# A change to a kernel

A Trainium2 kernel in raw Bass. Each change is traced through the code before it is run; then its result is given, and at the end why.

## The inputs

From the reference program:

~~~python
kernel_name = 'mk_gps_d1_gnn_r8_a39a78'
~~~

The reference program's inputs, by name, type and shape:

~~~text
x: float32 [6250, 256]
src: int32 [100000]
dst: int32 [100000]
L0_gnn_W: float32 [256, 256]
L0_gnn_conv_bias: float32 [256]
L0_gnn_ln_weight: float32 [256]
L0_gnn_ln_bias: float32 [256]
L0_gnn_prelu_a: float32 [1]
L0_mix_t: float32 [4]
L0_mix_w_qkv: float32 [256, 384]
L0_mix_mem_kv: float32 [2, 4, 32, 4]
L0_mix_w_out: float32 [128, 256]
L0_mix_b_out: float32 [256]
L0_mix_g_out: float32 [256]
L0_mix_g_pre: float32 [256]
L0_ffn_gamma: float32 [256]
L0_ffn_beta: float32 [256]
L0_ffn_Wr: float32 [256, 8]
L0_ffn_br: float32 [8]
L0_ffn_W1: float32 [8, 256, 512]
L0_ffn_b1: float32 [8, 512]
L0_ffn_W2: float32 [8, 512, 256]
L0_ffn_b2: float32 [8, 256]
~~~

## The kernel

This version passes the check below. Parts that the changes do not touch are left out, as marked.

~~~python
import concourse.bass as bass
from concourse import mybir
from contextlib import ExitStack
f32, i32, bf16 = mybir.dt.float32, mybir.dt.int32, mybir.dt.bfloat16
ALU, ACT, AX = mybir.AluOpType, mybir.ActivationFunctionType, mybir.AxisListType
P = 128
N, E, D = 6250, 100000, 256
NX, HID, EPS = 8, 512, 1e-5
HEADS, DH, MEM = 4, 32, 4
KC = D // P
HC = HID // P
T = -(-N // P)
TAIL = N - (T - 1) * P
NP = T * P
GC = 4
GE = GC * P
NG = -(-E // GE)
GH = NG // 2
WIN = 96
# ... lines 20 to 22 left out
ACCW = (N // WIN + 1) * WIN + 16
assert ACCW >= N + WIN and NG == 2 * GH and NG == 4 * T and NC % (2 * OHC) == 0 and T % 4 == 1
PADNODE = 8191
SW = -(-N // WIN)
# ... lines 27 to 32 stand in the diff
W1ROW = KC * HID + HC
# ... lines 34 to 41 stand in the diff
        def semaphore(phase, name):
            phase.append(nc.alloc_semaphore(name))
            return phase[-1]
# ... lines 45 to 48 left out
        R2 = sb("R2", [P, KC * NP])
        R3 = sb("R3", [P, KC * ACCW])
        RG = sb("RG", [P, 4 * W1ROW])
# ... lines 52 to 55 left out
        y_all = R2[:, :].rearrange("p (t f) -> p t f", f=D)
        acc = R3[:, :].rearrange("p (k n) -> p k n", k=KC)
        grows = RG[:, 0:16 * D].rearrange("p (s f) -> p s f", f=D)
# ... lines 59 to 61 left out
        idxb = sb("idxb", [P, 2, 16], i32)
# ... lines 63 to 68 left out
        iwin = sb("iwin", [P, P])
        valid = sb("valid", [P, 1])
# ... lines 71 to 102 left out
        slot = sb("slot", [P, 4, D])
        slotb = sb("slotb", [P, 2, D])
# ... lines 105 to 109 left out
        S_t = sb("S_t", [P, 2, GC, WIN])
        ps = [ctx.enter_context(nc.psum_tensor(f"ps{i}", [P, 512], f32)) for i in range(8)]
# ... lines 112 to 116 left out
            def done(self, ins):
                self.n = self.n + 1
                ins.then_inc(self.s, 1)
                self.eng.wait_ge(self.s, self.n)
# ... lines 121 to 127 left out
        dTi = R3[:, 7000:7000 + NC].bitcast(i32)
        hiI = R3[:, 7800:7800 + NC].bitcast(i32)
        loI = R3[:, 8600:8600 + NC].bitcast(i32)
        hiB = R3[:, 9400:9400 + NC // 2].bitcast(bf16)
        loB = R3[:, 9800:9800 + NC // 2].bitcast(bf16)
        iox = RG[:, 0:P * OHC // 2].bitcast(bf16).rearrange("p (j c) -> p j c", c=OHC)
        ohlo = [RG[:, 1000 + 1300 * k:1000 + 1300 * k + P * OHC // 2].bitcast(bf16)
                .rearrange("p (j c) -> p j c", c=OHC) for k in range(2)]
# ... lines 136 to 142 stand in the diff
        LASTG = E - (NG - 1) * GE
        phase = []
# ... lines 145 to 151 stand in the diff
            dv = semaphore(phase, "p_dve_order")
            pl = semaphore(phase, "p_pool_order")
# ... lines 154 to 165 left out
            zt_ps = semaphore(phase, "p_zT_psum")
            zt_ok = semaphore(phase, "p_zT_copied")
# ... lines 168 to 188 stand in the diff
                        sp.dma_start(table[bass.ds((i * UN + u) * P, P), :], slot[:, u, :]).then_inc(tw[u], 16)
                sp.wait_ge(z_ok, T)
# ... lines 191 to 197 stand in the diff
                    (wqkv[:, :, :], a_wqkv.rearrange("(k p) n -> p k n", p=P)),
                    (gw[:, :, :], a_gw.rearrange("(k p) n -> p k n", p=P)),
# ... lines 200 to 204 left out
                    (bout[:, :], a_bout.unsqueeze(0).to_broadcast([P, D])),
                    (gout[:, :], a_gout.unsqueeze(0).to_broadcast([P, D])),
                    (cbias[:, :], a_cb.unsqueeze(0).to_broadcast([P, D])),
                    (lnw[:, :], a_lnw.unsqueeze(0).to_broadcast([P, D])),
# ... lines 209 to 238 left out
            def _(pool):
                n = 0
                def step(ins):
                    nonlocal n
                    n += 1
                    ins.then_inc(pl, 1)
                    pool.wait_ge(pl, n)
                step(nc.gpsimd.memset(ident[:, :], 0.0))
                step(nc.gpsimd.affine_select(out=ident[:, :], in_=ident[:, :], compare_op=ALU.not_equal, fill=1.0,
                                             base=0, pattern=[[-1, P]], channel_multiplier=1))
# ... lines 249 to 255 left out
                step(nc.gpsimd.affine_select(out=tri[:, :], in_=ones[:, :], compare_op=ALU.is_gt, fill=0.0,
                                             base=0, pattern=[[1, P]], channel_multiplier=-1))
                step(nc.gpsimd.affine_select(out=valid[:, :], in_=ones[:, 0:1], compare_op=ALU.is_gt, fill=0.0,
                                             base=TAIL, pattern=[[0, 1]], channel_multiplier=-1))
# ... lines 260 to 265 left out
                nc.gpsimd.memset(acc[:, :, N:ACCW], 0.0).then_inc(pl, 1)
                nc.gpsimd.tensor_copy(acc[:, :, 0:N], zT[:, :, 0:N]).then_inc(pl, 1)
                pool.wait_ge(pl, n + 2)
            @block.tensor
            def _(pe):
# ... lines 271 to 294 left out
                nc.tensor.matmul(ps[7][:, 0:T], zeroB, zeroB[:, 0:T], start=False, stop=True).then_inc(deg_ok, 1)
                def flip(t, u):
                    pe.wait_ge(z_ok, t + 1)
                    pe.wait_ge(zt_ok, t + 1)
                    for k in range(KC):
                        last = nc.tensor.transpose(ps[u % 2][:, k * P:(k + 1) * P], slot[:, u, k * P:(k + 1) * P],
                                                   ident[:, :])
                    last.then_inc(zt_ps, 1)
                with nc.tensor.Fori(0, U) as i:
                    for u in range(UN):
                        flip(i * UN + u, u)
# ... lines 306 to 312 stand in the diff
                nc.vector.memset(dstrel[:, NG, :], -1.0)
                nc.vector.memset(zeroB, 0.0).then_inc(oh_ok, 1)
# ... lines 315 to 319 left out
                ch.done(nc.vector.tensor_reduce(cols[h, 0:2], dstf[h, :, :], AX.X, ALU.min))
# ... lines 321 to 347 left out
                with nc.vector.Fori(0, OHB // 2) as i:
                    for k in range(2):
# ... lines 350 to 354 left out
                        nc.vector.tensor_tensor(ohhi[k], hi.to_broadcast([P, T, OHC]), iox[:, 0:T, :],
                                                ALU.is_equal).then_inc(oh_ok, 1)
                for k in range(7):
                    v.wait_ge(x_in[k], 16 * (2 if k == 6 else 1))
# ... lines 359 to 398 left out
                def keep(t, u):
                    v.wait_ge(zt_ps, t + 1)
                    nc.vector.tensor_copy(zT[:, :, bass.ds(t * P, P)],
                                          ps[u % 2][:, 0:D].rearrange("p (k n) -> p k n", k=KC)).then_inc(zt_ok, 1)
# ... lines 403 to 408 left out
                nc.vector.tensor_copy(zT[:, :, (T - 1) * P:T * P],
                                      ps[0][:, 0:D].rearrange("p (k n) -> p k n", k=KC)).then_inc(zt_ok, 1)
# ... lines 411 to 421 left out
        phase = []
        with nc.Block() as block:
            got = [semaphore(phase, f"a_rows{k}") for k in range(16)]
            idx_ok = semaphore(phase, "a_indices")
            turns = semaphore(phase, "a_turns")
# ... lines 427 to 452 left out
            def _(pool):
                flat = srci[:, 0:NG, :].rearrange("p g c -> p (g c)")
                def turn(first, half, count):
                    pool.wait_ge(pe_done, first + 1)
                    nc.gpsimd.tensor_copy(idxb[:, half, :], flat[:, bass.ds(first * 4, 16)]).then_inc(idx_ok, 1)
                    pool.wait_ge(idx_ok, count)
                    pool.sem_inc(turns, 1)
                    for s in range(16):
                        if s % 4 == 0 and s:
                            pool.wait_ge(pe_done, first + (s // 4 + 1))
                            pool.sem_inc(turns, 1)
                        nc.gpsimd.indirect_dma_start(
                            out=grows[:, s, :], out_offset=None, in_=table,
                            in_offset=bass.IndirectOffsetOnAxis(ap=idxb[:, half, s:s + 1], axis=0),
                        ).then_inc(got[s], 16)
                with nc.gpsimd.Fori(0, NG // 8) as i:
                    for half in range(2):
                        turn(i * 8 + 4 * half, half, i * 2 + (half + 1))
                turn(NG - 4, 0, NG // 4)
            @block.tensor
            def _(pe):
                pe.sem_inc(pe_done, 4)
                def aggregate(g, r, turn):
                    pe.wait_ge(s_ok, g + 1)
                    pe.wait_ge(acc_ok, g + 1)
                    for h in range(KC):
                        for c in range(GC):
                            if h == 0:
                                pe.wait_ge(got[4 * r + c], turn * 16 + 16)
# ... lines 482 to 554 left out
            def _(act):
# ... lines 556 to 571 left out
                act.activation(emk, mk[:, :], ACT.Exp, bias=negM).then_inc(mem_ok, 1)
# ... lines 573 to 608 left out
            def _(v):
# ... lines 610 to 614 left out
                def onehots(g, r):
                    v.wait_ge(pe_done, g + 3)
                    nc.vector.tensor_tensor(
                        S_t[:, r % 2, :, :],
                        dstrel[:, bass.ds(g, 1), :].rearrange("p g c -> p (g c)").unsqueeze(2).to_broadcast([P, GC, WIN]),
                        iwin[:, 0:WIN].unsqueeze(1).to_broadcast([P, GC, WIN]), ALU.is_equal).then_inc(s_ok, 1)
# ... lines 621 to 683 left out
                def query_norm(t, u, link):
                    v.wait_ge(q_ev, t + 1)
                    q, top, tot = qsl[:, u, :], small[:, 8:12], small[:, 12:16]
# ... lines 687 to 692 left out
                    nc.vector.tensor_tensor(heads(ksl[:, u, :]), heads(q),
                                            tot.unsqueeze(2).to_broadcast([P, HEADS, DH]), ALU.mult).then_inc(q_n, 1)
# ... lines 695 to 709 left out
        phase = []
        with nc.Block() as block:
            rows_in = [semaphore(phase, f"s_rows{k}") for k in range(GC)]
            idx_ok = semaphore(phase, "s_indices")
            turns = semaphore(phase, "s_turns")
# ... lines 715 to 720 left out
            def _(pool):
                flag = nc.gpsimd.value_load(flag_i[0:1, 0:1], min_val=0, max_val=1)
                with nc.gpsimd.If(flag > 0):
                    with nc.gpsimd.Fori(0, NG) as g:
                        pool.wait_ge(sum_ok, g * SW + 1)
                        nc.gpsimd.tensor_copy(idxb[:, 0, 0:GC], srci[:, bass.ds(g, 1), :].rearrange("p g c -> p (g c)"))\
                            .then_inc(idx_ok, 1)
                        pool.wait_ge(idx_ok, g + 1)
                        pool.sem_inc(turns, 1)
                        for c in range(GC):
                            nc.gpsimd.indirect_dma_start(
                                out=grows[:, c, :], out_offset=None, in_=table,
                                in_offset=bass.IndirectOffsetOnAxis(ap=idxb[:, 0, c:c + 1], axis=0),
                            ).then_inc(rows_in[c], 16)
                        for c in range(GC):
                            pool.wait_ge(rows_in[c], g * 16 + 16)
            @block.tensor
            def _(pe):
                flag = nc.tensor.value_load(flag_i[0:1, 0:1], min_val=0, max_val=1)
                with nc.tensor.If(flag > 0):
                    with nc.tensor.Fori(0, NG) as g:
                        for c in range(GC):
                            pe.wait_ge(rows_in[c], g * 16 + 16)
                        for c in range(GC):
                            pe.wait_ge(rows_in[c], g * 16 + 16)
                        pe.sem_inc(turns, 1)
                        with nc.tensor.Fori(0, SW) as w:
                            pe.wait_ge(hot_ok, g * SW + w + 1)
                            for h in range(KC):
                                for c in range(GC):
                                    last = nc.tensor.matmul(window(2)[:, h, :], grows[:, c, h * P:(h + 1) * P],
                                                            S_t[:, 0, c, :], start=c == 0, stop=c == GC - 1)
                            last.then_inc(prod_ok, 1)
            @block.vector
            def _(v):
                v.sem_inc(sum_ok, 1)
                flag = nc.vector.value_load(flag_i[0:1, 0:1], min_val=0, max_val=1)
                with nc.vector.If(flag > 0):
                    with nc.vector.Fori(0, NG) as g:
# ... lines 760 to 762 left out
                        v.sem_inc(turns, 1)
                        with nc.vector.Fori(0, SW) as w:
                            nc.vector.tensor_tensor(S_t[:, 0, :, :], dcur.unsqueeze(2).to_broadcast([P, GC, WIN]),
                                                    iwin[:, 0:WIN].unsqueeze(1).to_broadcast([P, GC, WIN]),
                                                    ALU.is_equal).then_inc(hot_ok, 1)
# ... lines 768 to 778 left out
        phase = []
        with nc.Block() as block:
# ... lines 781 to 784 left out
            xb_ok = semaphore(phase, "c_x_plus_norm")
# ... lines 786 to 793 left out
            def _(sp):
                def x_tile(t, u, rows=P):
                    sp.wait_ge(res_ok, t + 1)
                    src_ = a_x[bass.ds(t * P, P), :] if rows == P else a_x[(T - 1) * P:N, :]
                    sp.dma_start(grows[0:rows, u, :], src_).then_inc(xs_in[u], 16)
                with nc.sync.Fori(0, U) as i:
                    for u in range(UN):
                        x_tile(i * UN + u, u)
                x_tile(T - 1, 0, TAIL)
            @block.scalar
            def _(act):
                act.wait_ge(root_in, 1)
                act.activation(sa[:, :], sc[:, :], ACT.Sqrt).then_inc(root_ok, 1)
                def tile(t, u, turn):
                    act.wait_ge(pr_ok, t + 1)
                    act.activation(slot[:, u, :].rearrange("p (k n) -> p k n", k=KC), acc[:, :, bass.ds(t * P, P)],
                                   ACT.Copy).then_inc(at_ok, 1)
                    act.wait_ge(xs_in[u], turn * 16 + 16)
                    act.activation(grows[:, u, :], grows[:, u, :], ACT.Identity, scale=x1s[:, bass.ds(t, 1)],
                                   bias=x1b[:, bass.ds(t, 1)]).then_inc(xb_ok, 1)
                with nc.scalar.Fori(0, U) as i:
                    for u in range(UN):
                        tile(i * UN + u, u, i)
                tile(T - 1, 0, U)
                act.wait_ge(root_in, 2)
                act.activation(small[:, 30:31], small[:, 31:32], ACT.Sqrt).then_inc(root_ok, 1)
            @block.tensor
            def _(pe):
                pe.sem_inc(pr_ok, 4)
                def tile(t, u):
                    pe.wait_ge(at_ok, t + 1)
                    pe.wait_ge(y_ok, t + 1)
                    for k in range(KC):
                        last = nc.tensor.matmul(ps[u % 2][:, 0:D], slot[:, u, k * P:(k + 1) * P], gw[:, k, :],
                                                start=k == 0, stop=k == KC - 1)
                    last.then_inc(pr_ok, 1)
                with nc.tensor.Fori(0, U) as i:
                    for u in range(UN):
                        tile(i * UN + u, u)
                tile(T - 1, 0)
                for n in range(2):
                    pe.wait_ge(part, n + 1)
                    nc.tensor.matmul(ps[2][:, n:n + 1], ones[:, :], small[:, 24 + n:25 + n], start=True,
                                     stop=True).then_inc(whole, 1)
            @block.gpsimd
            def _(pool):
                pool.sem_inc(res_ok, 4)
                def tile(t, u):
                    pool.wait_ge(xb_ok, t + 1)
                    pool.wait_ge(on_ok, t + 1)
                    row = o_all[:, bass.ds(t, 1), :].rearrange("p a f -> p (a f)")
                    nc.gpsimd.tensor_tensor(row, row, grows[:, u, :], ALU.add).then_inc(res_ok, 1)
                with nc.gpsimd.Fori(0, U) as i:
                    for u in range(UN):
                        tile(i * UN + u, u)
                tile(T - 1, 0)
            @block.vector
            def _(v):
# ... lines 852 to 916 left out
        L, M1, M2, MM, LA, LB, LC, LD = (lanes(k) for k in range(8))
        rt = R3[:, room + 8 * T * NX:]
        top, sec, w1c, w2c = rt[:, 0:T], rt[:, T:2 * T], x1s, x1b
        r8, eb = rt[:, 2 * T:2 * T + NX], rt[:, 2 * T + NX:2 * T + 2 * NX]
# ... lines 921 to 930 stand in the diff
            y1 = semaphore(phase, "r_scaled")
            y2 = semaphore(phase, "r_shifted")
# ... lines 933 to 940 left out
            n_ok = semaphore(phase, "r_n_ready")
            keep = [semaphore(phase, f"r_n_kept{k}") for k in range(4)]
# ... lines 943 to 946 left out
            ex_in = semaphore(phase, "r_exp_in")
            ex_ok = semaphore(phase, "r_exp_done")
# ... lines 949 to 966 stand in the diff
                def negative(t, u):
                    act.wait_ge(y2, t + 1)
                    act.activation(slotb[:, u % 2, :], slot[:, 2 + u % 2, :], ACT.Relu, scale=-1.0).then_inc(ng_ok, 1)
                with nc.scalar.Fori(0, U) as i:
# ... lines 971 to 977 left out
                def norm(t, u, turn):
                    act.wait_ge(keep[u], turn * 16)
                    act.wait_ge(f_ps, t + 1)
                    act.activation(slot[:, u, :], o_all[:, bass.ds(t, 1), :].rearrange("p a f -> p (a f)"),
                                   ACT.Identity, scale=zs_s[:, bass.ds(t, 1)],
                                   bias=zs_b[:, bass.ds(t, 1)]).then_inc(n_ok, 1)
# ... lines 984 to 987 left out
                norm(T - 1, 0, U)
                act.wait_ge(ex_in, 1)
                act.activation(w2c[:, :], sec, ACT.Exp).then_inc(ex_ok, 1)
            @block.gpsimd
            def _(pool):
                def residual(t, u):
                    pool.wait_ge(y2, t + 1)
                    row = o_all[:, bass.ds(t, 1), :].rearrange("p a f -> p (a f)")
                    nc.gpsimd.tensor_tensor(row, row, slot[:, 2 + u % 2, :], ALU.add).then_inc(xa_ok, 1)
                with nc.gpsimd.Fori(0, U) as i:
# ... lines 998 to 1013 stand in the diff
                    pe.wait_ge(n_ok, t + 1)
                    pe.wait_ge(f_ok, t + 1)
                    for k in range(KC):
                        last = nc.tensor.transpose(ps[u % 2][:, k * P:(k + 1) * P], slot[:, u, k * P:(k + 1) * P],
                                                   ident[:, :])
                    last.then_inc(f_ps, 1)
                def logits(t, u):
                    pe.wait_ge(f_ok, t + 3)
                    pe.wait_ge(l_ok, t + 1)
                    for k in range(KC):
                        last = nc.tensor.matmul(ps[2 + u % 2][:, 0:NX], uT[u % 2][:, k * P:(k + 1) * P], wr[:, k, :],
# ... lines 1025 to 1027 left out
                with nc.tensor.Fori(0, U) as i:
                    for u in range(UN):
                        flip(i * UN + (u + 1), (u + 1) % UN)
                        logits(i * UN + u, u)
                logits(T - 1, 0)
                pe.wait_ge(hot, 1)
# ... lines 1034 to 1041 stand in the diff
                def scale_shift(t, u):
                    nc.vector.tensor_tensor(slot[:, u % 2, :], y_all[:, bass.ds(t, 1), :].rearrange("p a f -> p (a f)"),
                                            aw, ALU.mult).then_inc(y1, 1)
                    v.wait_ge(y1, t + 1)
                    if not (isinstance(t, int) and t < 2):
                        v.wait_ge(xa_ok, t - 1)
                    nc.vector.tensor_tensor(slot[:, 2 + u % 2, :], slot[:, u % 2, :], bw, ALU.add).then_inc(y2, 1)
                def finish(t, u):
# ... lines 1050 to 1052 left out
                    nc.vector.scalar_tensor_tensor(row, slotb[:, u % 2, :], a1, row, ALU.mult, ALU.add).then_inc(x_ok, 1)
# ... lines 1054 to 1089 left out
                def widen(t, u):
                    v.wait_ge(f_ps, t + 5)
                    for k in range(KC):
                        last = nc.vector.tensor_scalar(uT[u % 2][:, k * P:(k + 1) * P], ps[u % 2][:, k * P:(k + 1) * P],
                                                       gamma[:, k:k + 1], beta[:, k:k + 1], ALU.mult, ALU.add)
                    last.then_inc(f_ok, 1)
                def collect(t, u):
                    v.wait_ge(l_ps, t + 1)
                    nc.vector.tensor_tensor(L[:, bass.ds(t, 1), :].rearrange("p a f -> p (a f)"),
                                            ps[2 + u % 2][:, 0:NX], brr[:, :], ALU.add).then_inc(l_ok, 1)
# ... lines 1100 to 1138 left out
                ch.done(nc.vector.tensor_scalar(mask[:, 0:T], iwin[:, 0:T], float(P), None, ALU.mult))
                ev = LD.rearrange("p t e -> p (t e)").rearrange("p (e t) -> p e t", e=NX)
                ch.done(nc.vector.tensor_tensor(ev, cnt.unsqueeze(2).to_broadcast([P, NX, T]),
                                                mask[:, 0:T].unsqueeze(1).to_broadcast([P, NX, T]), ALU.is_gt))
                ch.done(nc.vector.tensor_reduce(tl, ev, AX.X, ALU.add))
                ch.done(nc.vector.tensor_copy(cumt, tl))
                for e in range(1, NX):
                    ch.done(nc.vector.tensor_tensor(cumt[:, e:e + 1], cumt[:, e:e + 1], cumt[:, e - 1:e], ALU.add))
                ch.done(nc.vector.tensor_tensor(eb, cumt, tl, ALU.subtract))
                ch.done(nc.vector.tensor_scalar(eb, eb, float(P), None, ALU.mult))
# ... lines 1149 to 1165 stand in the diff
        yr = R2[:, 4 * D:8 * D].rearrange("p (s f) -> p s f", s=4)
        ur = R2[:, 8 * D:10 * D].rearrange("p (s k n) -> p s k n", s=2, k=KC)
        hr = R2[:, 10 * D:10 * D + 2 * HID].rearrange("p (s h n) -> p s h n", s=2, h=HC)
        b2s = R2[:, 16 * D:16 * D + NX * D].rearrange("p (e f) -> p e f", e=NX)
        phase = []
        with nc.Block() as block:
            b2_in = semaphore(phase, "e_b2_in")
            x_in = [semaphore(phase, f"e_x{k}") for k in range(4)]
            w_in = [semaphore(phase, f"e_w{k}") for k in range(4)]
            xt_ps = semaphore(phase, "e_xT_psum")
            u_ok = semaphore(phase, "e_xT_ready")
            h_ps = semaphore(phase, "e_h_psum")
            h_ok = semaphore(phase, "e_gelu")
# ... lines 1179 to 1184 stand in the diff
            def _(sp):
                sp.dma_start(R2[:, 16 * D:16 * D + NX * D], a_b2.unsqueeze(0).to_broadcast([P, NX * D])).then_inc(b2_in, 16)
# ... lines 1187 to 1193 stand in the diff
                with nc.sync.Fori(0, LOOPS) as i:
                    for u in range(4):
# ... lines 1196 to 1202 stand in the diff
                pe.sem_inc(u_ok, 2)
                pe.sem_inc(y_ps, 2)
                def flip(t, s, turn):
                    pe.wait_ge(x_in[s], turn * 16 + 16)
                    pe.wait_ge(u_ok, t + 1)
                    for k in range(KC):
                        last = nc.tensor.transpose(psX[s % 2][:, k * P:(k + 1) * P], xr[:, s, k * P:(k + 1) * P],
                                                   ident[:, :])
                    last.then_inc(xt_ps, 1)
                def hidden(t, s, turn):
                    pe.wait_ge(w_in[s], turn * 16 + 16)
                    pe.wait_ge(u_ok, t + 3)
# ... lines 1215 to 1221 left out
                def rows(t, s):
# ... lines 1223 to 1240 left out
            def _(act):
                act.sem_inc(h_ok, 4)
                def gelu(t, s):
                    act.wait_ge(h_ps, t + 1)
                    act.wait_ge(y_ps, t + 1)
                    for h in range(HC):
                        last = act.activation(hr[:, s % 2, h, :], psH[s % 2][:, h * P:(h + 1) * P], ACT.Gelu,
                                              bias=w1r[:, s, KC * HID + h:KC * HID + h + 1])
                    last.then_inc(h_ok, 1)
                gelu(0, 0)
                with nc.scalar.Fori(0, LOOPS) as i:
                    for u in range(4):
                        gelu(i * 4 + (u + 1), (u + 1) % 4)
            @block.vector
            def _(v):
                v.sem_inc(y_ok, 2)
                def widen(t, s):
                    v.wait_ge(xt_ps, t + 1)
                    for k in range(KC):
                        last = nc.vector.tensor_scalar(ur[:, s % 2, k, :], psX[s % 2][:, k * P:(k + 1) * P],
                                                       gamma[:, k:k + 1], beta[:, k:k + 1], ALU.mult, ALU.add)
                    last.then_inc(u_ok, 1)
# ... lines 1263 to 1352 stand in the diff
    import numpy as np
    import concourse.bacc as bacc
# ... lines 1355 to 1378 left out
~~~

## The check

Each version is built for the chip and then run in the instruction-level simulator with its race detector on. The run must end, and the outputs must be finite and agree with the reference within bounds. A version can fail by a data race, a semaphore race, a deadlock, NaN or inf, wrong values, a read of memory that it has not written, or a refusal by the build. The simulator fills memory that was never written with NaN and refuses most reads of bytes that still belong to an earlier tile.

## Change 1, to the kernel above

~~~diff
--- before.py
+++ after.py
@@ -27,6 +27,8 @@
 NTILE = (2 * N + NX * (P - 1)) // P
 NSTEP = NTILE + 1
 assert (NTILE - 1) % 4 == 0
+IB = 7
+assert 2 * T == 14 * IB
 UN = 4
 U = T // UN
 KVW = 257
@@ -34,8 +36,7 @@
 def build(nc, a_x, a_src, a_dst, a_gw, a_cb, a_lnw, a_lnb, a_pre, a_wqkv, a_mk, a_mv, a_wout, a_bout,
           a_gout, a_gpre, a_gamma, a_beta, a_wr, a_br, a_w1, a_w2, a_b2, a_out):
     table = nc.dram_tensor("table", (N, D), f32, kind="Internal").ap()
-    tokens = nc.dram_tensor("tokens", (NSTEP * P, D), f32, kind="Internal").ap()
-    results = nc.dram_tensor("results", (NTILE * P, D), f32, kind="Internal").ap()
+    results = nc.dram_tensor("results", (2 * N + NTILE * P, D), f32, kind="Internal").ap()
     with ExitStack() as ctx:
         def sb(name, shape, dt=f32):
             return ctx.enter_context(nc.sbuf_tensor(name, shape, dt))
@@ -136,7 +137,6 @@
         ohhi = [RG[:, 1900 + 1300 * k:1900 + 1300 * k + T * OHC // 2].bitcast(bf16)
                 .rearrange("p (j c) -> p j c", c=OHC) for k in range(2)]
         zeroB = slotb[:, 0, 0:P // 2].bitcast(bf16)
-        zero_t = RG[:, 3600:3600 + D]
         iwin_i = slotb[:, 1, 0:P].bitcast(i32)
         cols = sb("cols", [P, 8])
         FULL = GH * GE
@@ -145,7 +145,6 @@
         with nc.Block() as block:
             pads = semaphore(phase, "p_pads")
             e_in = semaphore(phase, "p_edges_in")
-            zeroed = semaphore(phase, "p_zeroed")
             x_in = [semaphore(phase, f"p_x_in{k}") for k in range(7)]
             w_in = semaphore(phase, "p_weights_in")
             const = semaphore(phase, "p_const")
@@ -168,21 +167,19 @@
             tw = [semaphore(phase, f"p_table{k}") for k in range(4)]
             @block.sync
             def _(sp):
-                sp.wait_ge(pads, 3)
+                sp.wait_ge(pads, 2)
                 for src_, dst_ in ((a_dst, dst_ld), (a_src, src_ld)):
                     sp.dma_start(dst_[0:GH, 0, :], src_[0:FULL].rearrange("(p e) -> p e", e=GE)).then_inc(e_in, 16)
                     sp.dma_start(dst_[0:GH - 1, 1, :],
                                  src_[FULL:2 * FULL - GE].rearrange("(p e) -> p e", e=GE)).then_inc(e_in, 16)
                     sp.dma_start(dst_[GH - 1:GH, 1, 0:LASTG],
                                  src_[2 * FULL - GE:E].rearrange("(p e) -> p e", p=1)).then_inc(e_in, 16)
-                sp.wait_ge(pads, 4)
+                sp.wait_ge(pads, 3)
                 for k in range(7):
                     lo, hi = 7 * k, min(7 * k + 7, T - 1)
                     sp.dma_start(x_all[:, lo:hi, :],
                                  a_x[lo * P:hi * P, :].rearrange("(t p) f -> p t f", p=P)).then_inc(x_in[k], 16)
                 sp.dma_start(x_all[0:TAIL, T - 1, :], a_x[(T - 1) * P:N, :]).then_inc(x_in[6], 16)
-                sp.dma_start(tokens.rearrange("(t p) f -> p t f", p=P),
-                             zero_t.unsqueeze(1).to_broadcast([P, NSTEP, D])).then_inc(zeroed, 16)
                 with nc.sync.Fori(0, U) as i:
                     for u in range(UN):
                         sp.wait_ge(z_ok, i * UN + (u + 1))
@@ -191,7 +188,6 @@
                 sp.dma_start(table[(T - 1) * P:N, :], slot[0:TAIL, 0, :]).then_inc(tw[0], 16)
                 for u in range(UN):
                     sp.wait_ge(tw[u], 16 * (U + (1 if u == 0 else 0)))
-                sp.wait_ge(zeroed, 16)
             @block.scalar
             def _(act):
                 for d_, s_ in (
@@ -306,7 +302,6 @@
                 flip(T - 1, 0)
             @block.vector
             def _(v):
-                nc.vector.memset(zero_t, 0.0).then_inc(pads, 1)
                 nc.vector.memset(dst_ld[:, 1, :], PADNODE).then_inc(pads, 1)
                 nc.vector.memset(src_ld[:, 1, :], 0).then_inc(pads, 1)
                 nc.vector.memset(x_all[:, T - 1, :], 0.0).then_inc(pads, 1)
@@ -921,10 +916,22 @@
         tl, cumt = rt[:, 2 * T + 2 * NX:2 * T + 3 * NX], rt[:, 2 * T + 3 * NX:2 * T + 4 * NX]
         cnt = rt[:, 2 * T + 5 * NX:2 * T + 6 * NX]
         mask, eidf = (rt[:, 160 + 128 * k:160 + 128 * k + NSTEP] for k in range(2))
-        ints = S_t[:, :, :, :].rearrange("p s c w -> p (s c w)").bitcast(i32)
-        pos = ints[:, 0:2 * T].rearrange("p (t k) -> p t k", k=2)
-        eid_i = ints[0:1, 128:128 + NSTEP]
+        flat = S_t[:, :, :, :].rearrange("p s c w -> p (s c w)")
+        ints = flat.bitcast(i32)
+        gat, sct, eid_i = ints[:, 0:NTILE], ints[:, NTILE:2 * NTILE], ints[0:1, 2 * NTILE:2 * NTILE + NSTEP]
+        tag_i, dump_i = ints[:, 320:320 + 2 * T], ints[:, 320 + 2 * T:320 + 2 * T + NTILE]
+        tag = flat[:, 530:530 + 2 * T]
+        dump = flat[:, 640:640 + NTILE]
+        posf, hif, lof = (rt[:, 500 + 100 * k:500 + 100 * k + 2 * T] for k in range(3))
+        pos_i, part_i = (rt[:, 800 + 100 * k:800 + 100 * k + 2 * T].bitcast(i32) for k in range(2))
+        pad = rt[:, 1000:1000 + NTILE]
+        held = rt[:, 1110:1110 + NTILE]
+        held_i = rt[:, 1220:1220 + NTILE].bitcast(i32)
+        lo1 = [R2[:, n * IB * P:(n + 1) * IB * P].rearrange("p (c j) -> p c j", c=IB) for n in range(2)]
+        hi1 = [R2[:, 2 * IB * P + n * IB * NTILE:2 * IB * P + (n + 1) * IB * NTILE]
+               .rearrange("p (c j) -> p c j", c=IB) for n in range(2)]
         uT = [grows[:, 4 + k, :] for k in range(2)]
+        zero_c = grows[:, 6, 0:P]
         phase = []
         with nc.Block() as block:
             w2_in = semaphore(phase, "r_w2_in")
@@ -949,18 +956,25 @@
             hot = semaphore(phase, "r_choices")
             rank = semaphore(phase, "r_ranks_psum")
             placed = semaphore(phase, "r_places")
-            sent = semaphore(phase, "r_sent")
+            pl = semaphore(phase, "r_pool_order")
+            tags = semaphore(phase, "r_tags")
+            pl_hot = semaphore(phase, "r_place_onehots")
+            pl_tag = semaphore(phase, "r_place_onehots_tagged")
+            pl_free = semaphore(phase, "r_place_onehots_free")
+            inv_ok = semaphore(phase, "r_inverse_psum")
             @block.sync
             def _(sp):
                 sp.dma_start(R3[:, 0:room], a_w2).then_inc(w2_in, 16)
                 def keep_tile(t, u):
                     sp.wait_ge(n_ok, t + 1)
-                    sp.dma_start(y_all[:, bass.ds(t, 1), :].rearrange("p a f -> p (a f)"), slot[:, u, :])\
-                        .then_inc(keep[u], 16)
+                    sp.dma_start(table[bass.ds(t * P, P), :], slot[:, u, :]).then_inc(keep[u], 16)
                 with nc.sync.Fori(0, U) as i:
                     for u in range(UN):
                         keep_tile(i * UN + u, u)
-                keep_tile(T - 1, 0)
+                sp.wait_ge(n_ok, T)
+                sp.dma_start(table[(T - 1) * P:N, :], slot[0:TAIL, 0, :]).then_inc(keep[0], 16)
+                for u in range(UN):
+                    sp.wait_ge(keep[u], 16 * (U + (1 if u == 0 else 0)))
                 sp.wait_ge(w2_in, 16)
             @block.scalar
             def _(act):
@@ -998,16 +1012,18 @@
                     for u in range(UN):
                         residual(i * UN + u, u)
                 residual(T - 1, 0)
-                for u in range(UN):
-                    pool.wait_ge(keep[u], 16 * (U + (1 if u == 0 else 0)))
-                pool.wait_ge(placed, 1)
-                for t in range(T):
-                    rows = P if t < T - 1 else TAIL
-                    for k in range(2):
-                        nc.gpsimd.indirect_dma_start(
-                            out=tokens, out_offset=bass.IndirectOffsetOnAxis(ap=pos[0:rows, t, k:k + 1], axis=0),
-                            in_=y_all[0:rows, t, :], in_offset=None).then_inc(sent, 16)
-                pool.wait_ge(sent, 16 * 2 * T)
+                nc.gpsimd.iota(tag_i, pattern=[[2 * P, T], [1, 2]], base=1, channel_multiplier=2).then_inc(pl, 1)
+                nc.gpsimd.iota(dump_i, pattern=[[P, NTILE]], base=2 * N + 1, channel_multiplier=1).then_inc(pl, 1)
+                pool.wait_ge(pl, 2)
+                nc.gpsimd.tensor_copy(tag, tag_i).then_inc(tags, 1)
+                nc.gpsimd.tensor_copy(dump, dump_i).then_inc(tags, 1)
+                pool.wait_ge(tags, 2)
+                with nc.gpsimd.Fori(0, T // IB) as i:
+                    for n in range(2):
+                        m = i * 2 + n
+                        pool.wait_ge(pl_hot, m + 1)
+                        nc.gpsimd.tensor_tensor(hi1[n], hi1[n], tag[:, bass.ds(m * IB, IB)].unsqueeze(2)
+                                                .to_broadcast([P, IB, NTILE]), ALU.mult).then_inc(pl_tag, 1)
             @block.tensor
             def _(pe):
                 def flip(t, u):
@@ -1034,8 +1050,20 @@
                 nc.tensor.matmul(ps[4][:, 0:T * NX], tri[:, :], MM.rearrange("p t e -> p (t e)"), start=True, stop=True)
                 nc.tensor.matmul(ps[5][:, 0:T * NX], ones[:, :], MM.rearrange("p t e -> p (t e)"), start=True,
                                  stop=True).then_inc(rank, 1)
+                pe.sem_inc(pl_free, 2)
+                nc.tensor.matmul(ps[6][:, 0:NTILE], zero_c, zero_c[:, 0:NTILE], start=True, stop=False)
+                with nc.tensor.Fori(0, T // IB) as i:
+                    for n in range(2):
+                        pe.wait_ge(pl_tag, i * 2 + (n + 1))
+                        for c in range(IB):
+                            last = nc.tensor.matmul(ps[6][:, 0:NTILE], lo1[n][:, c, :], hi1[n][:, c, :],
+                                                    start=False, stop=False)
+                        last.then_inc(pl_free, 1)
+                nc.tensor.matmul(ps[6][:, 0:NTILE], zero_c, zero_c[:, 0:NTILE], start=False,
+                                 stop=True).then_inc(inv_ok, 1)
             @block.vector
             def _(v):
+                nc.vector.memset(zero_c, 0.0)
                 v.sem_inc(x_ok, 2)
                 v.sem_inc(f_ok, 2)
                 v.sem_inc(l_ok, 2)
@@ -1149,17 +1177,43 @@
                 ch.done(nc.vector.tensor_tensor(LC, a, total, ALU.subtract))
                 ch.done(nc.vector.tensor_tensor(LC, LC, within, ALU.add))
                 ch.done(nc.vector.tensor_tensor(LC, LC, eb.unsqueeze(1).to_broadcast(shape), ALU.add))
+                pk = posf.rearrange("p (t k) -> p t k", k=2)
                 for k, m in ((0, M1), (1, M2)):
                     ch.done(nc.vector.tensor_tensor(LD, LC, m, ALU.mult))
-                    ch.done(nc.vector.tensor_reduce(top, LD, AX.X, ALU.add))
-                    ch.done(nc.vector.tensor_copy(pos[:, :, k], top))
-                v.sem_inc(placed, 1)
+                    ch.done(nc.vector.tensor_reduce(pk[:, :, k], LD, AX.X, ALU.add))
+                ch.done(nc.vector.tensor_copy(pos_i, posf))
+                ch.done(nc.vector.tensor_scalar(part_i, pos_i, 7, None, ALU.arith_shift_right))
+                ch.done(nc.vector.tensor_copy(hif, part_i))
+                ch.done(nc.vector.tensor_scalar(part_i, pos_i, P - 1, None, ALU.bitwise_and))
+                ch.done(nc.vector.tensor_copy(lof, part_i))
+                late = hif[:, 2 * T - 2:2 * T]
+                ch.done(nc.vector.tensor_scalar(late, late, 1.0, valid[:, :], ALU.add, ALU.mult))
+                ch.done(nc.vector.tensor_scalar(late, late, -1.0, None, ALU.add))
+                with nc.vector.Fori(0, T // IB) as i:
+                    for n in range(2):
+                        m = i * 2 + n
+                        v.wait_ge(pl_free, m + 1)
+                        nc.vector.tensor_tensor(hi1[n], hif[:, bass.ds(m * IB, IB)].unsqueeze(2)
+                                                .to_broadcast([P, IB, NTILE]), iwin[:, 0:NTILE].unsqueeze(1)
+                                                .to_broadcast([P, IB, NTILE]), ALU.is_equal)
+                        nc.vector.tensor_tensor(lo1[n], lof[:, bass.ds(m * IB, IB)].unsqueeze(2)
+                                                .to_broadcast([P, IB, P]), iwin[:, :].unsqueeze(1)
+                                                .to_broadcast([P, IB, P]), ALU.is_equal).then_inc(pl_hot, 1)
                 steps = iwin[:, 0:NSTEP]
                 ch.done(nc.vector.memset(eidf, 0.0))
                 for e in range(NX - 1):
                     ch.done(nc.vector.tensor_scalar(mask, steps, cumt[:, e:e + 1], None, ALU.is_ge))
                     ch.done(nc.vector.tensor_tensor(eidf, eidf, mask, ALU.add))
-                ch.done(nc.vector.tensor_copy(eid_i[0:1, :], eidf[0:1, :]))
+                ch.done(nc.vector.tensor_copy(eid_i, eidf[0:1, :]))
+                v.wait_ge(inv_ok, 1)
+                ch.done(nc.vector.tensor_copy(held, ps[6][:, 0:NTILE]))
+                ch.done(nc.vector.tensor_scalar(pad, held, 0.5, None, ALU.is_lt))
+                ch.done(nc.vector.tensor_tensor(pad, pad, dump, ALU.mult))
+                ch.done(nc.vector.scalar_tensor_tensor(pad, held, -1.0, pad, ALU.add, ALU.add))
+                ch.done(nc.vector.tensor_copy(sct, pad))
+                ch.done(nc.vector.tensor_scalar(held, held, -1.0, 0.0, ALU.add, ALU.max))
+                ch.done(nc.vector.tensor_copy(held_i, held))
+                ch.done(nc.vector.tensor_scalar(gat, held_i, 1, None, ALU.arith_shift_right))
         over(phase)
         w1r = RG[:, :].rearrange("p (s f) -> p s f", s=4)
         xr = R2[:, 0:4 * D].rearrange("p (s f) -> p s f", s=4)
@@ -1179,6 +1233,8 @@
             y_ps = semaphore(phase, "e_y_psum")
             y_ok = semaphore(phase, "e_y_ready")
             y_out = [semaphore(phase, f"e_y_stored{k}") for k in range(4)]
+            idx_ok = semaphore(phase, "e_indices")
+            turns = semaphore(phase, "e_turns")
             psX, psH, psY = [ps[0], ps[1]], [ps[2], ps[3]], [ps[4], ps[5]]
             LOOPS = (NTILE - 1) // 4
             @block.sync
@@ -1187,7 +1243,6 @@
                 def fetch(t, s):
                     e = nc.sync.value_load(eid_i[0:1, bass.ds(t, 1)], min_val=0, max_val=NX - 1)
                     sp.wait_ge(h_ok, t + 1)
-                    sp.dma_start(xr[:, s, :], tokens[bass.ds(t * P, P), :]).then_inc(x_in[s], 16)
                     sp.dma_start(w1r[:, s, :], a_w1[bass.ds(e, 1), :, :].rearrange("a p f -> (a p) f")).then_inc(w_in[s], 16)
                 fetch(0, 0)
                 fetch(1, 1)
@@ -1196,7 +1251,6 @@
                         fetch(i * 4 + (u + 2), (u + 2) % 4)
                 sp.wait_ge(b2_in, 16)
                 for s in range(4):
-                    sp.wait_ge(x_in[s], 16 * (LOOPS + (1 if s < 2 else 0)))
                     sp.wait_ge(w_in[s], 16 * (LOOPS + (1 if s < 2 else 0)))
             @block.tensor
             def _(pe):
@@ -1263,90 +1317,103 @@
                 def bias(t, s, turn):
                     e = nc.vector.value_load(eid_i[0:1, bass.ds(t, 1)], min_val=0, max_val=NX - 1)
                     v.wait_ge(y_ps, t + 3)
-                    v.wait_ge(y_out[s], turn * 16)
+                    if not (isinstance(turn, int) and turn == 0):
+                        v.wait_ge(y_out[s], turn * 16)
                     nc.vector.tensor_tensor(yr[:, s, :], psY[s % 2][:, 0:D],
                                             b2s[:, bass.ds(e, 1), :].rearrange("p a f -> p (a f)"),
                                             ALU.add).then_inc(y_ok, 1)
                 widen(0, 0)
                 widen(1, 1)
                 v.wait_ge(b2_in, 16)
-                with nc.vector.Fori(0, LOOPS) as i:
+                for t in range(4):
+                    widen(t + 2, (t + 2) % 4)
+                    bias(t, t, 0)
+                with nc.vector.Fori(1, LOOPS) as i:
                     for u in range(4):
                         widen(i * 4 + (u + 2), (u + 2) % 4)
                         bias(i * 4 + u, u, i)
                 bias(NTILE - 1, 0, LOOPS)
             @block.gpsimd
             def _(pool):
-                def store(t, s, turn):
+                def gather(t, s):
+                    pool.wait_ge(u_ok, t - 1)
+                    nc.gpsimd.tensor_copy(idxb[:, 0, s:s + 1], gat[:, bass.ds(t, 1)]).then_inc(idx_ok, 1)
+                    pool.wait_ge(idx_ok, t * 2 - 6)
+                    pool.sem_inc(turns, 1)
+                    rows_in(s)
+                def rows_in(s):
+                    nc.gpsimd.indirect_dma_start(
+                        out=xr[:, s, :], out_offset=None, in_=table,
+                        in_offset=bass.IndirectOffsetOnAxis(ap=idxb[:, 0, s:s + 1], axis=0)).then_inc(x_in[s], 16)
+                def scatter(t, s, behind=0):
                     pool.wait_ge(y_ok, t + 3)
-                    nc.gpsimd.dma_start(results[bass.ds(t * P, P), :], yr[:, s, :]).then_inc(y_out[s], 16)
-                with nc.gpsimd.Fori(0, LOOPS) as i:
+                    nc.gpsimd.tensor_copy(idxb[:, 1, s:s + 1], sct[:, bass.ds(t, 1)]).then_inc(idx_ok, 1)
+                    pool.wait_ge(idx_ok, t * 2 + (3 - behind))
+                    pool.sem_inc(turns, 1)
+                    nc.gpsimd.indirect_dma_start(
+                        out=results, out_offset=bass.IndirectOffsetOnAxis(ap=idxb[:, 1, s:s + 1], axis=0),
+                        in_=yr[:, s, :], in_offset=None).then_inc(y_out[s], 16)
+                nc.gpsimd.tensor_copy(idxb[:, 0, 0:4], gat[:, 0:4]).then_inc(idx_ok, 1)
+                pool.wait_ge(idx_ok, 1)
+                for s in range(4):
+                    rows_in(s)
+                with nc.gpsimd.Fori(0, LOOPS - 1) as i:
                     for u in range(4):
-                        store(i * 4 + u, u, i)
-                store(NTILE - 1, 0, LOOPS)
+                        gather(i * 4 + (u + 4), u)
+                        scatter(i * 4 + u, u)
+                gather(NTILE - 1, 0)
+                for n in range(5):
+                    scatter(NTILE - 5 + n, n % 4, n)
                 for s in range(4):
                     pool.wait_ge(y_out[s], 16 * (LOOPS + (1 if s == 0 else 0)))
         over(phase)
+        RS = 8
+        pairs = RG[:, 0:RS * 2 * D].rearrange("p (s f) -> p s f", s=RS)
+        assert T % RS == 1
         phase = []
         with nc.Block() as block:
-            got = [semaphore(phase, f"o_rows{k}") for k in range(8)]
-            idx_ok = semaphore(phase, "o_indices")
-            turns = semaphore(phase, "o_turns")
+            got = [semaphore(phase, f"o_rows{k}") for k in range(RS)]
             mid = semaphore(phase, "o_first_added")
             ok = semaphore(phase, "o_ready")
-            stored = [semaphore(phase, f"o_stored{k}") for k in range(4)]
-            @block.gpsimd
-            def _(pool):
-                def gather(t, u, col, turn, n=P):
-                    pool.wait_ge(ok, t + 1)
-                    pool.sem_inc(turns, 1)
-                    for k in range(2):
-                        nc.gpsimd.indirect_dma_start(
-                            out=grows[0:n, 2 * u + k, :], out_offset=None, in_=results,
-                            in_offset=bass.IndirectOffsetOnAxis(ap=idxb[0:n, u // 2, col + k:col + k + 1], axis=0),
-                        ).then_inc(got[2 * u + k], 16)
-                def indices(t, half, turn, n=2):
-                    for s in range(4):
-                        pool.wait_ge(got[4 * half + s], turn * 16)
-                    nc.gpsimd.tensor_copy(idxb[:, half, 0:2 * n], pos[:, bass.ds(t, n), :].rearrange("p t k -> p (t k)"))\
-                        .then_inc(idx_ok, 1)
-                    pool.wait_ge(idx_ok, turn * 2 + (half + 1))
-                with nc.gpsimd.Fori(0, U) as i:
-                    for half in range(2):
-                        indices(i * UN + 2 * half, half, i)
-                        for w in range(2):
-                            u = 2 * half + w
-                            gather(i * UN + u, u, 2 * w, i)
-                indices(T - 1, 0, U, 1)
-                gather(T - 1, 0, 0, U, TAIL)
+            stored = [semaphore(phase, f"o_stored{k}") for k in range(RS)]
+            @block.sync
+            def _(sp):
+                def load(t, s, n=P):
+                    sp.dma_start(pairs[0:n, s, :], results[bass.ds(t * (2 * P), 2 * n), :]
+                                 .rearrange("(p k) f -> p (k f)", k=2)).then_inc(got[s], 16)
+                for s in range(RS):
+                    load(s, s)
+                with nc.sync.Fori(1, T // RS) as i:
+                    for s in range(RS):
+                        sp.wait_ge(stored[s], i * 16)
+                        load(i * RS + s, s)
+                sp.wait_ge(stored[0], T // RS * 16)
+                load(T - 1, 0, TAIL)
             @block.vector
             def _(v):
-                v.sem_inc(ok, 4)
-                def combine(t, u, turn, n=P):
-                    for k in range(2):
-                        v.wait_ge(got[2 * u + k], turn * 16 + 16)
-                    v.wait_ge(stored[u], turn * 16)
+                def combine(t, s, turn, n=P):
+                    v.wait_ge(got[s], turn * 16 + 16)
                     x1 = o_all[0:n, bass.ds(t, 1), :].rearrange("p a f -> p (a f)")
-                    nc.vector.scalar_tensor_tensor(slotb[0:n, u % 2, :], grows[0:n, 2 * u, :], w1c[0:n, bass.ds(t, 1)],
+                    nc.vector.scalar_tensor_tensor(slotb[0:n, s % 2, :], pairs[0:n, s, 0:D], w1c[0:n, bass.ds(t, 1)],
                                                    x1, ALU.mult, ALU.add).then_inc(mid, 1)
                     v.wait_ge(mid, t + 1)
-                    nc.vector.scalar_tensor_tensor(slot[0:n, u, :], grows[0:n, 2 * u + 1, :],
-                                                   w2c[0:n, bass.ds(t, 1)], slotb[0:n, u % 2, :], ALU.mult,
+                    nc.vector.scalar_tensor_tensor(pairs[0:n, s, 0:D], pairs[0:n, s, D:2 * D],
+                                                   w2c[0:n, bass.ds(t, 1)], slotb[0:n, s % 2, :], ALU.mult,
                                                    ALU.add).then_inc(ok, 1)
-                with nc.vector.Fori(0, U) as i:
-                    for u in range(UN):
-                        combine(i * UN + u, u, i)
-                combine(T - 1, 0, U, TAIL)
-            @block.sync
-            def _(sp):
-                with nc.sync.Fori(0, U) as i:
-                    for u in range(UN):
-                        sp.wait_ge(ok, i * UN + (u + 5))
-                        sp.dma_start(a_out[bass.ds((i * UN + u) * P, P), :], slot[:, u, :]).then_inc(stored[u], 16)
-                sp.wait_ge(ok, T + 4)
-                sp.dma_start(a_out[(T - 1) * P:N, :], slot[0:TAIL, 0, :]).then_inc(stored[0], 16)
-                for u in range(UN):
-                    sp.wait_ge(stored[u], 16 * (U + (1 if u == 0 else 0)))
+                with nc.vector.Fori(0, T // RS) as i:
+                    for s in range(RS):
+                        combine(i * RS + s, s, i)
+                combine(T - 1, 0, T // RS, TAIL)
+            @block.scalar
+            def _(act):
+                with nc.scalar.Fori(0, T // RS) as i:
+                    for s in range(RS):
+                        act.wait_ge(ok, i * RS + (s + 1))
+                        act.dma_start(a_out[bass.ds((i * RS + s) * P, P), :], pairs[:, s, 0:D]).then_inc(stored[s], 16)
+                act.wait_ge(ok, T)
+                act.dma_start(a_out[(T - 1) * P:N, :], pairs[0:TAIL, 0, 0:D]).then_inc(stored[0], 16)
+                for s in range(RS):
+                    act.wait_ge(stored[s], 16 * (T // RS + (1 if s == 0 else 0)))
 def kernel(x, src, dst, L0_gnn_W, L0_gnn_conv_bias, L0_gnn_ln_weight, L0_gnn_ln_bias, L0_gnn_prelu_a, L0_mix_t,
            L0_mix_w_qkv, L0_mix_mem_kv, L0_mix_w_out, L0_mix_b_out, L0_mix_g_out, L0_mix_g_pre, L0_ffn_gamma,
            L0_ffn_beta, L0_ffn_Wr, L0_ffn_br, L0_ffn_W1, L0_ffn_b1, L0_ffn_W2, L0_ffn_b2):
~~~

### Trace

1. Hunks in order.
- Constants: IB = 7 and an assert.
- DRAM: `tokens` gone; `results` grows to 2N + NTILE*P rows.
- Prepare phase: `zero_t`, `zeroed`, the zeroing DMA and one `pads` increment go; the waits become 2 and 3.
- Router views: `gat`, `sct`, `eid_i`, `tag_i`, `dump_i`, `tag`, `dump` in S_t; scratch in `rt`; `lo1`, `hi1` in R2; `zero_c` in RG.
- Router semaphores: `pl`, `tags`, `pl_hot`, `pl_tag`, `pl_free`, `inv_ok` added; `sent` removed.
- Router sync: normalized rows go to `table`.
- Router Pool: iota, copies and tagging replace the scatter.
- Router PE: an accumulation in ps[6].
- Router vector: positions split and inverted.
- Expert phase: `idx_ok` and `turns` added; sync drops the token load and its end waits; vector peels its first four tiles; Pool gathers from `table` and scatters to `results`.
- Output phase: plain loads into `pairs`, combine in place, stores from the scalar queue.

2. Constants. T = 49, TAIL = 106, NTILE = 13516 // 128 = 105, NSTEP = 106, LOOPS = 26, U = 12. `2 * T == 14 * IB` is 98 = 98. `T // RS` is 6 and 49 % 8 = 1.

3. Does `pads` still add up? Three vector memsets remain: dst_ld, src_ld, x_all. `sp.wait_ge(pads, 2)` covers the first two and `sp.wait_ge(pads, 3)` the third. Any other waiter is in left-out lines. The end wait on `zeroed` left together with its DMA.

4. Do the S_t views overlap? S_t holds 2*4*96 = 768 words. gat is 0:105, sct 105:210, eid_i 210:316, tag_i 320:418, dump_i 418:523, tag 530:628, dump 640:745. They are disjoint and inside. For `rt`, R3 has 2*6352 = 12704 words. With w2 of 8*4*256 = 8192 words and lanes of 3136 words, 1376 remain, while held_i ends at 1325. lo1 and hi1 end at 1792 + 1470 = 3262 of R2's 12544. All fit.

5. Who writes `zero_c` before PE reads it? The vector memset is first in that engine's list and has no increment. PE reads it after `pe.wait_ge(hot, 1)`, a much later vector event. The Trainium skill calls the vector queue strict FIFO, so the later completion covers it. Whether slot 6 of `grows` has another router user is not printed.

6. Inversion handshake. Block m = 0 needs pl_free 1 and m = 1 needs 2, both met by `pe.sem_inc(pl_free, 2)`. Block 2 needs 3, so PE has finished block 0. Block 13 needs 14, while 2 + 12 are available once block 11 is done. Pool waits pl_hot m+1 and multiplies hi1 in place; PE waits pl_tag m+1. lo1 carries the pl_hot increment, so it is ready as well. Each reuse is closed by pl_free.

7. Inversion values. Tag is 2*(t*128 + p) + k + 1. Held minus 1, shifted right by 1, is the node. Padding becomes node 0 for the gather. For the scatter, padding becomes dump - 1 = 2N + 128*tile + p, at most 12500 + 13439 = 25939, the last row of `results`. Rows p >= 106 of the last tile get hi = (hi+1)*0 - 1 = -1, which matches no column. ps[6] opens with one start=True matmul and all later ones add to it. `dump` is read after `inv_ok`, which follows pl_tag, which follows `pool.wait_ge(tags, 2)`.

8. Table writes. Forty-eight full tiles and 106 tail rows make 6250. `act.wait_ge(keep[u], turn * 16)` protects the slots, and the sync end waits are 13 on slot 0 and 12 on the others, times 16.

9. Pool index counts in the expert phase. The opening copy gives 1. gather(4) makes 2 and waits 8-6 = 2; scatter(0) makes 3 and waits 3. A middle trip: gather(54) follows 1 + 50*2 = 101, makes 102 and waits 108-6 = 102. At i = 24, u = 3, gather(103) waits 200 and scatter(99) waits 201. gather(104) waits 202; the five tail scatters wait 203, 204, 205, 206, 207. All agree.

10. Slot reuse. gather(t) waits u_ok >= t-1, which is widen(t-4) done (2 + (t-3)). That implies the transposes of that xr slot are finished. Scatter waits y_ok >= t+3, so bias(t) is done, and bias had waited for the preceding scatter of its slot. Both directions are guarded.

11. Are as many tiles gathered as are consumed? Pool gathers tiles 0..3, then `Fori(0, LOOPS - 1)` with t = i*4 + u + 4, i = 0..24, giving 4..103, then tile 104. That is 105 tiles. Slot 1 receives tiles 1, 5, ..., 101: 1 + 25 = 26 gathers, so x_in[1] stops at 416.

12. What does vector consume? widen(0), widen(1), then t = 0..3 gives widen(2)..widen(5). `Fori(1, LOOPS)` runs `widen(i * 4 + (u + 2), (u + 2) % 4)`: i = 1, u = 0 is 6; i = 13 gives 54..57; i = 25, u = 3 is widen(105, 1). That call does `v.wait_ge(xt_ps, t + 1)`, which is 106. This is the extra step NSTEP = NTILE + 1 exists for.

13. Can xt_ps reach 106? The printed increment is `last.then_inc(xt_ps, 1)` in `flip`, one per flip, so tile 105 must be flipped. `flip` waits `x_in[s] >= turn * 16 + 16`. Tile 105 is in slot 1 on turn 26, hence 432. The removed end wait, `16 * (LOOPS + (1 if s < 2 else 0))`, shows 27 arrivals on slot 1 before. The PE call lines are left out, but the diff does not touch them, and a lower threshold would have let the old load race with this transpose. Nothing else printed in this phase increments x_in: sync's `xr` load was deleted, and `fetch` for tile 105 now brings only weights.

14. Consequence. PE stops in flip(105) at 416 of 432. Vector stops in widen(105), ahead of bias(103) in its order. y_ok then stays at 2 + 103 = 105, and Pool's scatter(103) waits for 106. Pool has no gather left that could release PE. The stall does not depend on timing.

15. Output phase, briefly. Load t reads rows 256t..256t+255, node pairs laid side by side. Slot reuse waits stored[s] >= i*16, and the combine writes the half it already read through `mid`. The tail reads rows 12288..12499. No fault shows, but the run never gets there.

16. Weighing. Index arithmetic, layouts and handshakes close. The gather count is one tile short of the 106 flips that vector's wait demands, and this holds on every schedule. No certain fault precedes it. The remaining doubt is the unprinted PE call list. Forecast: the run hangs near the end of the expert phase.

Verdict before the run: it deadlocks (chance of passing: 5 in 100).

### Result

The version deadlocked.

~~~text
DeadlockException: Deadlock detected!
simulate(): machine quiescent with 8 timeline(s) still parked — deadlock:
  The program has branches, so an instruction said to be still to come may never run.
  Core 0: PE is stuck at I-4644 (EventSemaphore, just before kernel.py:1263): e_x1 (Sem102) is 416 and must be >= 432. Everything found on this core that adds to it has run; PL I-5124 (DMACopy, kernel.py:1345) is the last in program order.
  Core 0: ACT is stuck at I-4789 (EventSemaphore, just before kernel.py:1301): e_h_psum (Sem111) is 104 and must be >= 105. PE I-4461 (Matmult, kernel.py:1272) adds 1 on each pass of its loop, and PE is stuck in that loop at I-4644; 3 more instructions would add to it.
  Core 0: PL is stuck at I-5245 (TensorCopy, kernel.py:1350): e_y_ready (Sem114) is 105 and must be >= 106. DVE I-4925 (TensorTensor, kernel.py:1322) adds 1 on each pass of its loop, and DVE is stuck in that loop at I-4999; 4 more instructions would add to it.
  Core 0: SP is stuck at I-5274 (EventSemaphore): barrier_Pool_Activation_PE_DVE_SP_release (Sem97) is 0 and must be >= 1. PL I-5277 (EventSemaphore, just before kernel.py:47) would add 4, but comes 13 instructions after I-5245, where PL is stuck; 2 more instructions would add to it.
  Core 0: DVE is stuck at I-4999 (TensorScalarPtr, kernel.py:1314): e_xT_psum (Sem109) is 105 and must be >= 106. PE I-4448 (Matmult, kernel.py:1263) adds 1 on each pass of its loop, and PE is st
~~~

## Trying a fix

Step 11 counted 26 arrivals on slot 1; steps 13 and 14 derived the stall. The message's e_x1 416 against 432 stops PE at tile 105's flip; e_xT_psum 105 against 106 stops DVE, and e_y_ready 105 against 106 stops Pool. Tile 105 needs a 27th arrival.

~~~diff
--- before.py
+++ after.py
@@ -1363,4 +1363,6 @@
                         scatter(i * 4 + u, u)
                 gather(NTILE - 1, 0)
+                pool.wait_ge(u_ok, NTILE - 1)
+                rows_in(1)
                 for n in range(5):
                     scatter(NTILE - 5 + n, n % 4, n)
~~~

The added rows_in(1) lifts x_in[1] to 432. Its wait, u_ok at 104, follows widen(101), so xr slot 1 is free. The index column still holds tile 101's valid nodes, so gat[:, 105] is never read and idx_ok keeps its counts. No pending scatter is needed for that wait. The unused rows are finite. What remains is a fault in the output phase, which has not run; its waits and slots recount correctly. Chance of passing: 86 in 100.

The patched version passed the check.

The run confirms that the 27th arrival clears the stall and that the outputs agree with the reference within bounds; the patched version was not run on a chip. It cures the fault and keeps the change. It adds one gather whose rows are discarded and gives up no overlap, since scatter(100) waits for bias(100), which follows widen(102) anyway. Ending the look-ahead at tile 104 would also mend it, but needs PE's left-out calls changed too.

## Why change 1 failed

A wait for a count ends only if that many arrivals are issued, even for a tile whose result is discarded. Before the change `fetch` issued the `tokens` load beside the weights, so look-ahead and arrivals shared one loop. The rule comes from the code's counts. A chip would hang too: the Trainium skill's page on debugging hangs names unsatisfiable semaphore waits as a cause (not run).

The trace in hindsight. The forecast was right. Steps 11 to 14 decided it, and they hold. Step 13 rested on left-out PE call lines and inferred flip(105) from vector's wait and the removed end wait of 27 arrivals; the message settles it, with PE stuck on e_x1. The patched version, with the inversion, index counts and output phase otherwise unchanged, bears out steps 3 to 10 and 15 in the simulator only.

To carry over. When a change moves the instructions that raise a semaphore, or alters the bounds of their loop, count the arrivals per slot against the consumer's last wait, including a look-ahead tile whose result is discarded.
